# Decoder stack of scan, cross, MoE, rotary, box-attention and tanh chain sublayers

A Trainium2 kernel in raw Bass, and a series of changes to it. Each change is traced through the code, then its result is given.

The activations stay in `k.x` as eight tiles of 128 rows, and `decoder` runs one phase after another, each with one instruction stream per engine inside its own block. The sublayer phases normalise `k.x` on the Vector engine, transpose it through PSUM on the tensor engine, copy it to `k.zT`, compute, and add their result back into `k.x`. Inside a phase semaphores carry the hand-overs: producers attach `then_inc` to the instruction, consumers use `wait_ge`, and `Link` makes an engine wait for its own previous instruction. `box_phase` follows a static plan whose items take turns in PSUM slots, while the Pool engine builds five rows of `sums` for each batch and the sync engine streams `pairs` into two buffers. `chain_phase` adds the last tanh term and `store_phase` writes `k.x` to the output.

## The inputs

The reference program's inputs, by name, type and shape:

~~~text
x: float32 [4, 256, 128]
ctx_1024: float32 [4, 256, 128]
fside_BxSx4_0: float32 [4, 256, 4]
L0_attn_A: float32 [128, 128]
L0_attn_Bm: float32 [128, 128]
L0_attn_W_imp: float32 [128, 128]
L0_attn_W_ctx: float32 [128, 128]
L0_xattn_Wq: float32 [128, 128]
L0_xattn_bq: float32 [128]
L0_xattn_Wk: float32 [128, 128]
L0_xattn_bk: float32 [128]
L0_xattn_Wv: float32 [128, 128]
L0_xattn_bv: float32 [128]
L0_xattn_Wo: float32 [128, 128]
L0_xattn_bo: float32 [128]
L0_ffn_gate_w: float32 [128, 8]
L0_ffn_w1: float32 [8, 128, 512]
L0_ffn_w2: float32 [8, 512, 128]
L1_attn_w_q: float32 [128, 128]
L1_attn_w_k: float32 [128, 128]
L1_attn_w_v: float32 [128, 128]
L1_attn_w_o: float32 [128, 128]
L1_xattn_Wq: float32 [1024, 128]
L1_xattn_bq: float32 [1024]
L1_xattn_Wk: float32 [1024, 128]
L1_xattn_bk: float32 [1024]
L1_xattn_Wv: float32 [1024, 128]
L1_xattn_bv: float32 [1024]
L1_xattn_Wo: float32 [128, 1024]
L1_xattn_bo: float32 [128]
L1_xattn_Wg: float32 [16, 8]
L1_xattn_bg: float32 [16]
L1_ffn_weight: float32 [128, 128]
L1_ffn_aux_weight1: float32 [128, 128]
L1_ffn_aux_weight2: float32 [128, 128]
L1_ffn_bias: float32 [128]
~~~

## The kernel

This version passes the check below. Parts that the changes do not touch are left out, as marked.

~~~python
from contextlib import ExitStack
from types import SimpleNamespace
import concourse.bass as bass
import numpy as np
from concourse import mybir
F32 = mybir.dt.float32
BF16 = mybir.dt.bfloat16
I32 = mybir.dt.int32
ALU = mybir.AluOpType
ACT = mybir.ActivationFunctionType
AX_X = mybir.AxisListType.X
B, S, D = 4, 256, 128
T = B * S
P = 128
NT = T // P
KB = S // P
H = 16
HD = D // H
G = 4
NG = H // G
HS = P // G
E, F = 8, 512
FC = F // P
DK = 64
NC = H * DK // P
EPS = 1e-5
RSQRT_GUESS = float(0x5F3759DF)
WEIGHTS = [("A", P), ("A_T", P), ("Bm", P), ("W_ctx_T", P), ("wq0", NG * P), ("wk0", NG * P),
           ("wv0", P), ("wo0", P), ("gate", E), ("wq1", P), ("wk1", P), ("wv1", P), ("wo1", P),
           ("ffn1", P), ("ffn2", P), ("ffn3", P), ("bq0", NG), ("bk0", 2 * NG), ("bq2", NC), ("bk2", NC)]
WIDE = [("wq2", H * DK), ("wk2", H * DK), ("wv2", H * DK), ("wo2", H * DK)]
ROWS = [("bv0", D), ("bo0", D), ("bo2", D), ("ffn_b", D), ("bv2", H * DK)]
CONSTS = [("ident", P), ("cos", KB * P), ("sin", KB * P), ("rank", E)]
def columns(parts):
    at, out = 0, {}
    for name, n in parts:
        out[name] = slice(at, at + n)
        at += n
    return out, at
W_AT, W_COLS = columns(WEIGHTS)
WIDE_AT, WIDE_COLS = columns(WIDE)
ROW_AT, ROW_COLS = columns(ROWS)
CONST_AT, CONST_COLS = columns(CONSTS)
class Link:
    def __init__(self, eng, sem):
        self.eng, self.sem, self.n = eng, sem, 0
    def __call__(self, ins):
        self.n += 1
        ins.then_inc(self.sem, 1)
        self.eng.wait_ge(self.sem, self.n)
def half(t4):
    return slice(t4 * 512, t4 * 512 + 512)
def tile(t):
    return slice(t * P, t * P + P)
def norm_sems(k, name):
    return SimpleNamespace(**{n: k.sem(f"{name}_{n}") for n in (
        "norm_step", "z_ready", "zT_in_psum", "zT_lo", "zT_hi")})
def norm_vector(dve, k, s):
    step = Link(dve, s.norm_step)
    for t in range(NT):
        ins = dve.bn_stats(k.stats[:, t, :], k.x[:, t, :])
    step(ins)
    for t in range(NT):
        ins = dve.bn_aggr(k.mv[:, t, :], k.stats[:, t, :])
    step(ins)
    step(dve.tensor_scalar(k.var[:, :], k.mv[:, :, 1], EPS, None, ALU.add))
    step(dve.tensor_scalar(k.rstd[:, :].bitcast(I32), k.var[:, :].bitcast(I32), -0.5, RSQRT_GUESS,
                           ALU.mult, ALU.add))
    for _ in range(3):
        step(dve.tensor_tensor(k.newton[:, :], k.rstd[:, :], k.rstd[:, :], ALU.mult))
        step(dve.scalar_tensor_tensor(out=k.newton[:, :], in0=k.newton[:, :], scalar=-0.5, in1=k.var[:, :],
                                      op0=ALU.mult, op1=ALU.mult))
        step(dve.scalar_tensor_tensor(out=k.rstd[:, :], in0=k.newton[:, :], scalar=1.5, in1=k.rstd[:, :],
                                      op0=ALU.add, op1=ALU.mult))
    for t in range(NT):
        dve.tensor_scalar(k.z[:, t, :], k.x[:, t, :], k.mv[:, t, 0:1], k.rstd[:, t:t + 1],
                          ALU.subtract, ALU.mult).then_inc(s.z_ready, 1)
    dve.wait_ge(s.zT_in_psum, NT // 2)
    dve.tensor_copy(k.zT[:, half(0)], k.ps[:, 0, :]).then_inc(s.zT_lo, 1)
def norm_tensor(pe, k, s):
    for t in range(NT):
        pe.wait_ge(s.z_ready, t + 1)
        pe.transpose(k.ps[:, t // 4, tile(t % 4)], k.z[:, t, :], k.ident).then_inc(s.zT_in_psum, 1)
def norm_scalar(act, k, s):
    act.wait_ge(s.zT_in_psum, NT)
    act.activation(k.zT[:, half(1)], k.ps[:, 1, :], ACT.Copy).then_inc(s.zT_hi, 1)
def wait_zT(eng, s):
    eng.wait_ge(s.zT_lo, 1)
    eng.wait_ge(s.zT_hi, 1)
def load_phase(nc, k, ins):
    with nc.Block() as block:
        @block.sync
        def _(sp):
            sp.dma_start(k.x[:, :, :], ins["x"].rearrange("(t p) d -> p t d", p=P)).then_inc(k.x_loaded, 16)
            sp.dma_start(k.const[:, :], ins["const"]).then_inc(k.const_loaded, 16)
            sp.dma_start(k.weights[:, :], ins["weights"]).then_inc(k.weights_loaded, 16)
            sp.dma_start(k.ctxT[:, :], ins["ctx_T"]).then_inc(k.ctx_loaded, 16)
            sp.dma_start(k.rows[:, :], ins["rows"].partition_broadcast(P)).then_inc(k.rows_loaded, 16)
            sp.dma_start(k.wide[:, :], ins["wide"]).then_inc(k.wide_loaded, 16)
LEVELS = S.bit_length() - 1
def scan_phase(nc, k):
# ... lines 102 to 108 left out
    W = k.w
    with ExitStack() as ctx:
        powers = ctx.enter_context(nc.sbuf_tensor("powers", [P, LEVELS, 2, P], F32))
        hs = ctx.enter_context(nc.sbuf_tensor("scan_h", [P, T], F32))
# ... lines 113 to 118 left out
        def _(dve):
            dve.wait_ge(k.x_loaded, 16)
            norm_vector(dve, k, s)
            for level in range(1, LEVELS):
                dve.wait_ge(power_step, level)
                dve.tensor_copy(powers[:, level, 0, :], k.ps[:, 6, 0:P]).then_inc(power_dve, 1)
            for level in range(LEVELS + 1):
                dve.wait_ge(level_done[0], level + 1)
                dve.tensor_copy(hs[:, half(0)], k.ps[:, 2, :]).then_inc(copied[0], 1)
            dve.wait_ge(out_ready, 1)
            dve.tensor_tensor(k.x[:, 0:4, :], k.x[:, 0:4, :], k.ps[:, 4, :].rearrange("p (t d) -> p t d", d=D), ALU.add)
            dve.wait_ge(out_ready, 2)
            dve.tensor_tensor(k.x[:, 4:8, :], k.x[:, 4:8, :], k.ps[:, 5, :].rearrange("p (t d) -> p t d", d=D), ALU.add)
        @block.scalar
        def _(act):
            norm_scalar(act, k, s)
            for level in range(1, LEVELS):
                act.wait_ge(power_step, level)
                act.activation(powers[:, level, 1, :], k.ps[:, 7, 0:P], ACT.Copy).then_inc(power_act, 1)
            for level in range(LEVELS + 1):
                act.wait_ge(level_done[1], level + 1)
                act.activation(hs[:, half(1)], k.ps[:, 3, :], ACT.Copy).then_inc(copied[1], 1)
        @block.tensor
        def _(pe):
            pe.wait_ge(k.const_loaded, 16)
            norm_tensor(pe, k, s)
            pe.wait_ge(k.weights_loaded, 16)
            def square(level):
                if level > 1:
# ... lines 148 to 168 left out
                    mm.then_inc(level_done[i], 1)
            for i in range(2):
                pe.wait_ge(copied[i], LEVELS + 1)
                for t in range(4):
                    mm = pe.matmul(k.ps[:, 4 + i, tile(t)], hs[:, tile(4 * i + t)], W["W_ctx_T"],
                                   start=True, stop=True)
                mm.then_inc(out_ready, 1)
def narrow_sems(k, name):
    s = norm_sems(k, name)
    for n in ("proj_ready", "bias_added", "q_copied", "k_copied", "v_copied", "scores_ready", "max_ready", "maxT_ready",
              "q_shifted", "scoresT_ready", "exp_ready", "pv_ready", "pv_copied", "outT_ready", "mix_step",
              "diff_ready", "mix_weights", "att_ready", "attT_ready", "attT_lo", "attT_hi", "out_ready", "prep"):
        s.__dict__[n] = k.sem(f"{name}_{n}")
    return s
def narrow_buffers(nc, ctx, sublayer):
    def sb(name, shape):
        return ctx.enter_context(nc.sbuf_tensor(f"{sublayer}_{name}", shape, F32))
    n = SimpleNamespace()
    n.q = sb("q", [P, NG, T])
    n.k = sb("k", [P, NG, T])
    n.v = sb("v", [P, NT, H, HS])
    n.top = sb("top", [P, NT, NG, P])
    n.e = sb("e", [P, 2, G, 2, S])
    n.oT = sb("oT", [P, 2, NG, KB, S])
    n.att = sb("att", [P, NT, D])
    n.tmp = sb("products", [P, 2, NG, G, HD])
    n.mw = sb("block_weights", [P, NT, 2, H])
    n.mf = sb("factors", [P, 2, H])
    n.mt = sb("mix_tmp", [P, 2, H])
    n.ml = sb("mix_sum", [P, H])
    return n
def slot_heads(i):
    return [(g, gi) for g in (2 * (i % 2), 2 * (i % 2) + 1) for gi in (i // 2 % 2 * 2, i // 2 % 2 * 2 + 1)]
def first_pass_tensor(pe, k, n, s):
    def shift(t):
        pe.wait_ge(s.max_ready, NG * (t + 1))
        if t >= 2:
            pe.wait_ge(s.q_shifted, t - 1)
        for gi in range(NG):
            mm = pe.transpose(k.ps[:, 4 + t % 2, tile(gi)], n.top[:, t, gi, :], k.ident)
        mm.then_inc(s.maxT_ready, 1)
    for t in range(NT):
        b = t // KB
        for i in range(4 * t, 4 * t + 4):
            if i >= 2:
                pe.wait_ge(s.max_ready, i - 1)
            for g, gi in slot_heads(i):
                rows = slice(HS * g, HS * g + HS)
                mm = pe.matmul(k.ps[:, g, (gi % 2) * S:(gi % 2) * S + S],
                               n.q[rows, gi, tile(t)], n.k[rows, gi, b * S:b * S + S], start=True, stop=True)
            mm.then_inc(s.scores_ready, 1)
        if t >= 1:
            shift(t - 1)
    shift(NT - 1)
def first_pass_vector(dve, k, n, s, kinds):
    def shift(t):
        dve.wait_ge(s.maxT_ready, t + 1)
        dve.tensor_tensor(n.q[:, :, tile(t)], n.q[:, :, tile(t)],
                          k.ps[:, 4 + t % 2, :].rearrange("p (g c) -> p g c", c=P), ALU.subtract)\
           .then_inc(s.q_shifted, 1)
    for t in range(NT):
        for i in range(4 * t, 4 * t + 4):
            dve.wait_ge(s.scores_ready, i + 1)
            place, group = slot_heads(i)[0]
            top = n.top[:, t, group:group + 2, :].rearrange("p a (g c) -> p g a c", g=G)[
                :, place:place + 2, :, HD:HD + kinds]
            scores = k.ps[:, place:place + 2, :].rearrange("p g (a j c) -> p g a j c", a=2, j=kinds)
            dve.tensor_reduce(top, scores, AX_X, ALU.max).then_inc(s.max_ready, 1)
        if t >= 1:
            shift(t - 1)
    shift(NT - 1)
def second_pass_tensor(pe, k, n, s, kinds):
    def scores(j):
        b, kb = j // 8, j // 2 % 2
        if j >= 2:
            pe.wait_ge(s.exp_ready, j - 1)
        for g, gi in slot_heads(j // 4 * 2 + j % 2):
            rows = slice(HS * g, HS * g + HS)
            mm = pe.matmul(k.ps[:, g, (gi % 2) * S:(gi % 2) * S + S],
                           n.k[rows, gi, tile(b * KB + kb)], n.q[rows, gi, b * S:b * S + S], start=True, stop=True)
        mm.then_inc(s.scoresT_ready, 1)
    def values(r):
        b, pair, kb = r // 4, r // 2 % 2, r % 2
        pe.wait_ge(s.exp_ready, 2 * (r + 1))
        if kb == 0 and r >= 2:
            pe.wait_ge(s.pv_copied, r // 2)
        at = kb * S if kinds == 2 else 0
        for i in range(2):
            for g in range(G):
                mm = pe.matmul(k.ps[HS * g:HS * g + HS, 4 + i, at:at + S], n.v[:, b * KB + kb, G * (2 * pair + i) + g, :],
                               n.e[:, r % 2, g, i, :], start=(kb == 0 or kinds == 2), stop=(kb == 1 or kinds == 2),
                               skip_group_check=True)
        mm.then_inc(s.pv_ready, 1)
    def turn(b):
        pe.wait_ge(s.pv_copied, 2 * (b + 1))
        for i in range(KB):
            t = b * KB + i
            if t >= 1:
                pe.wait_ge(s.att_ready, t)
            for gi in range(NG):
                for kd in range(kinds):
                    mm = pe.transpose(k.ps[:, 6 + gi // 2, ((gi % 2) * 2 + kd) * P:((gi % 2) * 2 + kd) * P + P],
                                      n.oT[:, b % 2, gi, kd, tile(i)], k.ident)
            mm.then_inc(s.outT_ready, 1)
    rounds = B * 4
    pe.wait_ge(s.q_shifted, NT)
    for r in range(rounds):
        scores(2 * r)
# ... lines 277 to 283 left out
def second_pass_scalar(act, k, n, s, scale):
    for j in range(B * NG * KB):
        r, places = j // 2, slice(2 * (j % 2), 2 * (j % 2) + 2)
        act.wait_ge(s.scoresT_ready, j + 1)
        if r >= 2:
            act.wait_ge(s.pv_ready, r - 1)
# ... lines 290 to 354 left out
def row_over_tiles(k, name, tiles):
    return k.rows[:, ROW_AT[name]].unsqueeze(1).broadcast_to([P, tiles, D])
# ... lines 357 to 367 left out
def cross_phase(nc, k):
    s = narrow_sems(k, "cross")
    W = k.w
# ... lines 371 to 375 left out
        def _(pool):
            pool.memset(n.v[:, :, :, HD:HS], 0.0).then_inc(s.prep, 1)
            pool.wait_ge(s.prep, 1)
            pool.memset(n.v[:, :, :, HD:HD + 1], 1.0).then_inc(s.prep, 1)
            pool.memset(n.top[:, :, :, :], 0.0).then_inc(s.prep, 1)
        @block.vector
        def _(dve):
            dve.wait_ge(k.rows_loaded, 16)
            copy_values(dve, k, n, s, 5, 0, "bv0")
            norm_vector(dve, k, s)
            for i in range(NG * 2):
                dve.wait_ge(s.proj_ready, 2 + 2 * NG + i + 1)
                dve.tensor_scalar(n.q[:, i // 2, half(i % 2)], k.ps[:, 5 + i % 3, :],
                                  W["bq0"][:, i // 2:i // 2 + 1], None, ALU.add).then_inc(s.q_copied, 1)
            dve.wait_ge(s.prep, 3)
            first_pass_vector(dve, k, n, s, 2)
            step = Link(dve, s.diff_ready)
            m = n.top[:, :, :, :].rearrange("p t a (h c) -> p t (a h) c", h=G)
            step(dve.tensor_tensor(n.mw[:, :, 0, :], m[:, :, :, HD], m[:, :, :, HD + 1], ALU.subtract))
            step(dve.tensor_scalar(n.mw[:, :, 1, :], n.mw[:, :, 0, :], -1.0, 0.0, ALU.mult, ALU.min))
            step(dve.tensor_scalar(n.mw[:, :, 0, :], n.mw[:, :, 0, :], 0.0, None, ALU.min))
            dve.tensor_tensor(k.x[:, :, :], k.x[:, :, :], row_over_tiles(k, "bo0", NT), ALU.add).then_inc(s.bias_added, 1)
            second_pass_vector(dve, k, n, s, 2)
            dve.wait_ge(s.bias_added, 1)
            project_vector(dve, k, s)
        @block.scalar
        def _(act):
            act.wait_ge(k.weights_loaded, 16)
            for i in range(NG * 2):
                act.wait_ge(s.proj_ready, 2 + i + 1)
                for kb in range(KB):
                    src = k.ps[:, 2 + i % 3, :].rearrange("p (b c d) -> p b c d", c=KB, d=P)[:, :, kb, :]
                    dst = n.k[:, i // 2, half(i % 2)].rearrange("p (b c d) -> p b c d", c=KB, d=P)[:, :, kb, :]
                    ins = act.activation(dst, src, ACT.Identity, bias=W["bk0"][:, 2 * (i // 2) + kb:2 * (i // 2) + kb + 1])
                ins.then_inc(s.k_copied, 1)
            norm_scalar(act, k, s)
            act.wait_ge(s.diff_ready, 3)
            act.activation(n.mw[:, :, :, :], n.mw[:, :, :, :], ACT.Exp, scale=scale).then_inc(s.mix_weights, 1)
            second_pass_scalar(act, k, n, s, scale)
            project_scalar(act, k, s)
# ... lines 416 to 440 left out
def moe_phase(nc, k, ins):
# ... lines 442 to 451 left out
    with ExitStack() as ctx:
        def sb(name, shape):
            return ctx.enter_context(nc.sbuf_tensor(name, shape, F32))
# ... lines 455 to 465 left out
        def _(sp):
            sp.dma_start(w1[:, :, :], ins["w1"].rearrange("e d f -> d e f")).then_inc(loaded, 16)
            sp.dma_start(w2[:, :, :, :], ins["w2"].rearrange("e (c p) d -> p e c d", p=P)).then_inc(loaded, 16)
# ... lines 469 to 503 left out
        def _(act):
            norm_scalar(act, k, s)
            act.wait_ge(gap_ready, 1)
            act.activation(c4[:, :], c3[:, :], ACT.Exp).then_inc(gap_exp, 1)
            for i in range(E * 2 * FC):
                e, c, part = i // (2 * FC), i // 2 % FC, i % 2
                act.wait_ge(hidden_ready, i + 1)
                if e >= 2:
                    act.wait_ge(expert_ready, (e - 1) * NT)
                act.activation(h[:, e % 2, c, half(part)], k.ps[:, 4 + i % 4, :], ACT.Gelu_apprx_tanh)\
                   .then_inc(gelu_done, 1)
# ... lines 515 to 544 left out
def rotary_phase(nc, k):
# ... lines 546 to 551 left out
    W = k.w
# ... lines 553 to 558 left out
        def _(pool):
            pool.memset(n.e[:, :, :, :, :], 0.0).then_inc(s.prep, 1)
            pool.memset(n.oT[:, :, :, :, :], 0.0).then_inc(s.prep, 1)
            pool.wait_ge(s.prep, 2)
            pool.memset(kp[:, :, :, HD:HD + 1], 1.0).then_inc(s.prep, 1)
            pool.memset(n.v[:, :, :, HD:HS], 0.0).then_inc(s.prep, 1)
            pool.wait_ge(s.prep, 4)
            pool.memset(n.v[:, :, :, HD:HD + 1], 1.0).then_inc(s.prep, 1)
            pool.memset(n.top[:, :, :, :], 0.0).then_inc(s.prep, 1)
# ... lines 568 to 604 left out
        def _(act):
            norm_scalar(act, k, s)
            for t in range(NT):
                act.wait_ge(k_turned, t + 1)
                act.activation(n.k[:, :, tile(t)], k.ps[:, 6 + t % 2, :].rearrange("p (g c) -> p g c", c=P), ACT.Copy)\
                   .then_inc(s.k_copied, 1)
            second_pass_scalar(act, k, n, s, HD ** -0.5)
            project_scalar(act, k, s)
# ... lines 613 to 641 left out
QG = 16
NQ = S // QG
NPAIR = 4
RPAIR = NPAIR * QG
RSUM = 5
ROUND = 1.5 * 2.0 ** 23
TWO_PI_HI = 6.28125
TWO_PI_LO = float(2.0 * np.pi - 6.28125)
BELOW_PI = 3.1415925
U = DK + 1
def box_prep_phase(nc, k, ins):
# ... lines 653 to 670 left out
    with ExitStack() as ctx:
        def sb(name, shape):
            return ctx.enter_context(nc.sbuf_tensor(name, shape, F32))
# ... lines 674 to 687 left out
        def _(sp):
            sp.dma_start(rows[:, :, :], ins["box_rows"].partition_broadcast(P)).then_inc(box_in, 16)
            sp.dma_start(own[:, :, :], ins["boxes"].rearrange("(t p) c -> p t c", p=P)).then_inc(box_in, 16)
            sp.dma_start(ends[r5, :, :], ins["box_ends"]).then_inc(box_in, 16)
            sp.dma_start(k.box5[r5, :], ins["box5"]).then_inc(box_in, 16)
            for t in range(NT):
                b, i = t // KB, t % KB
                sp.wait_ge(sine_done, b + 1)
                sp.wait_ge(features, b + 1)
                sp.dma_start(k.pairs[b, :, i * P:i * P + P, :].rearrange("f q m -> q f m"), feat[:, t, :, :])\
                  .then_inc(k.pairs_stored, 16)
            sp.wait_ge(k.pairs_stored, 16 * NT)
        @block.vector
        def _(dve):
# ... lines 702 to 710 left out
            for b in range(B):
                for t in range(KB * b, KB * b + KB):
                    for c in range(2):
                        ins_ = dve.tensor_scalar(d[:, t, c, :], ckey[:, c, b * S:b * S + S], cown[:, t, c:c + 1],
                                                 None, ALU.subtract)
                ins_.then_inc(apart, 1)
            five = Link(dve, size_step)
            five(dve.tensor_tensor(y5[r5, 0, :], ends[r5, 0, :], ends[r5, 1, :], ALU.subtract))
            dve.tensor_scalar(y5[r5, 0, :], y5[r5, 0, :], 1.0, None, ALU.add).then_inc(size_ready, 1)
            for b in range(B):
                dve.wait_ge(absolute, b + 1)
# ... lines 722 to 725 left out
            for form in range(2):
# ... lines 727 to 734 left out
                five(dve.tensor_scalar(t5[r5, form, :], t5[r5, form, :], phase, BELOW_PI, ALU.add, ALU.min))
                dve.tensor_scalar(t5[r5, form, :], t5[r5, form, :], -BELOW_PI, None, ALU.max).then_inc(size_angle, 1)
            angle = Link(dve, angle_step)
            for b in range(B):
# ... lines 739 to 748 left out
        @block.gpsimd
        def _(pool):
            step = Link(pool, k.sem("box_pool_step"))
            for b in range(B):
                pool.wait_ge(logged, b + 1)
                y, n = d[:, 2 * b:2 * b + 2, :, :], turns[:, 2 * b:2 * b + 2, :, :]
                step(pool.tensor_scalar(y, y, 100.0, None, ALU.mult))
                step(pool.tensor_scalar(n, y, float(1 / (2 * np.pi)), ROUND, ALU.mult, ALU.add))
                pool.tensor_scalar(n, n, ROUND, None, ALU.subtract).then_inc(turns_ready, 1)
        @block.scalar
        def _(act):
            for b in range(B):
                act.wait_ge(apart, b + 1)
                for t in range(KB * b, KB * b + KB):
                    for c in range(2):
                        ins_ = act.activation(d[:, t, c, :], d[:, t, c, :], ACT.Abs, scale=size[:, t, c:c + 1])
                ins_.then_inc(absolute, 1)
            act.wait_ge(size_ready, 1)
            act.activation(y5[r5, 0, :], y5[r5, 0, :], ACT.Ln).then_inc(size_log, 1)
            for b in range(B):
                act.wait_ge(clipped, b + 1)
                act.activation(d[:, 2 * b:2 * b + 2, :, :], d[:, 2 * b:2 * b + 2, :, :], ACT.Ln).then_inc(logged, 1)
            for form in range(2):
                act.wait_ge(size_angle, form + 1)
                act.activation(k.size_waves[r5, form, :], t5[r5, form, :], ACT.Sin).then_inc(size_sine, 1)
            for b in range(B):
                angle, n = d[:, 2 * b:2 * b + 2, :, :], turns[:, 2 * b:2 * b + 2, :, :]
                act.wait_ge(angle_ready, b + 1)
                act.activation(n, angle, ACT.Sin, scale=0.5).then_inc(half_sine_step, 1)
                act.activation(feat[:, 2 * b:2 * b + 2, 0:2, :], angle, ACT.Sin).then_inc(sine_done, 1)
                act.wait_ge(half_sine_step, b + 1)
                act.activation(n, n, ACT.Square).then_inc(half_sine, 1)
# ... lines 781 to 803 left out
            plan += [("X", b, 0, j) for j in range(4)]
            for j in range(4):
                plan += [("X", b, 1, j), ("G", b, 0, 2 * j), ("G", b, 0, 2 * j + 1)]
    return plan
PV_HEADS = [range(0, 6), range(6, 11), range(11, 16)]
SLOT_USERS = {"K": "act", "Q": "dve", "V": "dve", "S": "dve", "M": "dve", "X": "act", "T": "act", "O": "dve"}
def box_phase(nc, k, ins):
    s = norm_sems(k, "box")
    prep = k.sem("box_prep")
    sums_loaded = k.sem("box_weights_loaded")
    pairs_loaded = [k.sem(f"box_pairs_loaded_{i}") for i in range(2)]
    sums_step = k.sem("box_sums_step")
    sums_ready = k.sem("box_sums_ready")
    slot_ready = k.sem("box_slot_ready")
    slot_freed = {"act": k.sem("box_slot_freed_act"), "dve": k.sem("box_slot_freed_dve")}
    g_ready = k.sem("box_g_ready")
    g_used = k.sem("box_g_used")
    pv_ready = k.sem("box_pv_ready")
    pv_used = k.sem("box_pv_used")
# ... lines 823 to 831 left out
    def freed(item):
        user = SLOT_USERS[item[0]]
        return slot_freed[user], sum(SLOT_USERS[i[0]] == user for i in slots[:slot_at[item] + 1])
    with ExitStack() as ctx:
        def sb(name, shape, dt=F32):
            return ctx.enter_context(nc.sbuf_tensor(name, shape, dt))
# ... lines 838 to 842 left out
        top3 = sb("box_top3", [P, 2, 2, 64], BF16)
        top3T = sb("box_top3T", [P, S], BF16)
        minus = sb("box_minus", [P, H, P], BF16)
        identb = sb("box_identb", [P, P], BF16)
        e = sb("box_e", [P, 3, S, H])
        pairs = sb("box_pairs", [P, 2, NQ, P])
        sums = sb("box_sums", [P, S, H])
        sums2 = sb("box_sums2", [P, S, H])
        att = sb("box_att", [P, 2, H, DK])
        rden = sb("box_rden", [P, 2, 8])
        attT = sb("box_attT", [P, NC, P])
        block = ctx.enter_context(nc.Block())
        r5 = slice(RPAIR, RPAIR + RSUM)
        rows = RPAIR + RSUM
        def slot(item):
            return 2 * (slot_at[item] % 2)
        @block.sync
        def _(sp):
            sp.dma_start(minus[:, :, :], ins["minus"]).then_inc(sums_loaded, 16)
            sp.dma_start(identb[:, :], ins["identb"]).then_inc(sums_loaded, 16)
            sp.dma_start(sums[0:RPAIR, :, :].rearrange("p (n q) h -> p n (q h)", q=QG),
                         ins["wg_rows"].unsqueeze(1).broadcast_to([RPAIR, NQ, H * QG])).then_inc(sums_loaded, 16)
            sp.wait_ge(k.pairs_stored, 16 * NT)
            for u in range(B * KB):
                b, kb = u // KB, u % KB
                if u >= 2:
                    sp.wait_ge(g_ready, (u - 1) * NQ // 2)
                for f in range(NPAIR):
                    sp.dma_start(pairs[QG * f:QG * f + QG, u % 2, :, :],
                                 k.pairs[b, f, :, kb * P:kb * P + P].rearrange("(n q) m -> q n m", q=QG))\
                      .then_inc(pairs_loaded[u % 2], 16)
                sp.dma_start(pairs[r5, u % 2, :, :], k.size_waves[r5, 0, b * S + kb * P:b * S + kb * P + P].unsqueeze(1)
                             .broadcast_to([RSUM, NQ, P])).then_inc(pairs_loaded[u % 2], 16)
        @block.gpsimd
        def _(pool):
            pool.memset(v2[:, :, :, :, DK:U], 1.0).then_inc(prep, 1)
            pool.memset(top3[:, :, :, :], 0.0).then_inc(prep, 1)
            pool.wait_ge(prep, 2)
            step = Link(pool, sums_step)
            full = [RSUM, S, H]
            for b in range(B):
                if b >= 1:
                    pool.wait_ge(sums_ready, b)
                    pool.wait_ge(g_ready, b * NQ)
                for form, dst in ((0, sums[r5, :, :]), (1, sums2[r5, :, :])):
                    step(pool.tensor_tensor(dst, k.size_waves[r5, form, b * S:b * S + S].unsqueeze(2).broadcast_to(full),
                                            k.box5[r5, 4 + H * form:4 + H * form + H].unsqueeze(1)
                                            .broadcast_to(full), ALU.mult))
                pool.tensor_tensor(sums[r5, :, :], sums[r5, :, :], sums2[r5, :, :], ALU.add).then_inc(sums_ready, 1)
        @block.tensor
        def _(pe):
            norm_tensor(pe, k, s)
            wait_zT(pe, s)
            pe.wait_ge(k.wide_loaded, 16)
            pe.wait_ge(sums_loaded, 48)
            wq, wk, wv, wo = (k.wide[:, WIDE_AT[n]] for n in ("wq2", "wk2", "wv2", "wo2"))
            def wait_freed(item):
                pe.wait_ge(*freed(item))
            for item in plan:
                kind, b = item[:2]
                if kind in SLOT_USERS:
                    bank = slot(item)
                    if slot_at[item] >= 2:
                        wait_freed(slots[slot_at[item] - 2])
# ... lines 907 to 937 left out
                elif kind == "G":
                    n = g_at[item]
                    u = KB * b + item[2]
                    pe.wait_ge(pairs_loaded[u % 2], 16 * (NPAIR + 1) * (u // 2 + 1))
                    pe.wait_ge(sums_ready, b + 1)
                    if n >= 2:
                        pe.wait_ge(g_used, n - 1)
# ... lines 945 to 949 left out
                elif kind == "P":
# ... lines 951 to 953 left out
                    if n >= 2:
                        pe.wait_ge(pv_used, n - 1)
                    for j, h in enumerate(PV_HEADS[item[3]]):
                        for kb in range(KB):
                            mm = pe.matmul(k.ps[:, 6 + n % 2, j * U:j * U + U],
                                           e[:, (KB * b + kb) % 3, tile(item[2]), h],
                                           v2[:, b % 2, kb, h, :], start=(kb == 0), stop=(kb == KB - 1))
                    mm.then_inc(pv_ready, 1)
                elif kind == "T":
                    pe.wait_ge(pv_used, pv_at[("P", b, item[2], 2)] + 1)
                    for c in range(NC):
                        mm = pe.transpose(k.ps[:, bank + c // 4, tile(c % 4)], att[:, item[2], 2 * c:2 * c + 2, :],
                                          k.ident)
                elif kind == "O":
                    wait_freed(("T", b, item[2]))
                    for c in range(NC):
                        mm = pe.matmul(k.ps[:, bank, 0:D], attT[:, c, :], wo[:, tile(c)], start=(c == 0),
                                       stop=(c == NC - 1))
                if kind in SLOT_USERS:
                    mm.then_inc(slot_ready, 1)
        @block.scalar
        def _(act):
            norm_scalar(act, k, s)
            for item in plan:
                kind, b = item[:2]
                if SLOT_USERS.get(kind) != "act":
                    continue
                act.wait_ge(slot_ready, slot_at[item] + 1)
                bank = slot(item)
                if kind == "K":
                    for j in range(4):
                        c = 4 * item[2] + j
                        ins_ = act.activation(k2[:, c, :], k.ps[:, bank + j // 2, j % 2 * S:j % 2 * S + S], ACT.Identity,
                                              bias=k.w["bk2"][:, c:c + 1])
                elif kind == "X":
                    for par in range(2):
                        ins_ = act.activation(
                            e[:, (KB * b + item[2]) % 3, :, 4 * item[3] + par:4 * item[3] + 4:2].rearrange("p q h -> p h q"),
                            k.ps[:, bank + par, :].rearrange("p (h q) -> p h q", h=2), ACT.Exp, scale=DK ** -0.5)
                else:
                    ins_ = act.activation(attT[:, :, :].rearrange("p (a c) t -> p a (c t)", a=2),
                                          k.ps[:, bank:bank + 2, :], ACT.Copy)
                ins_.then_inc(slot_freed["act"], 1)
        @block.vector
        def _(dve):
            norm_vector(dve, k, s)
            dve.wait_ge(prep, 2)
            split = Link(dve, split_step)
            pvl = Link(dve, pv_step)
            dve.wait_ge(s.zT_hi, 1)
            dve.tensor_tensor(k.x[:, :, :], k.x[:, :, :], row_over_tiles(k, "bo2", NT), ALU.add).then_inc(x_step, 1)
            dve.wait_ge(x_step, 1)
            for item in plan:
# ... lines 1007 to 1033 left out
                    dve.wait_ge(*freed(("X", b, item[2], 3)))
                    dve.scalar_tensor_tensor(out=part, in0=k.ps[:, 4 + n % 2, :], scalar=1e-6, in1=part, op0=ALU.max,
                                             op1=ALU.mult).then_inc(g_used, 1)
                elif kind == "P":
                    n = pv_at[item]
                    heads = PV_HEADS[item[3]]
                    m = len(heads)
                    dve.wait_ge(pv_ready, n + 1)
                    o = k.ps[:, 6 + n % 2, 0:m * U].rearrange("p (h c) -> p h c", c=U)
                    if n >= 2:
                        dve.wait_ge(pv_used, n - 1)
                    pvl(dve.reciprocal(rden[:, n % 2, 0:m], o[:, :, DK]))
                    dve.tensor_tensor(att[:, item[2], heads[0]:heads[0] + m, :], o[:, :, 0:DK],
                                      rden[:, n % 2, 0:m].unsqueeze(2).broadcast_to([P, m, DK]), ALU.mult).then_inc(pv_used, 1)
                if SLOT_USERS.get(kind) == "dve":
                    ins_.then_inc(slot_freed["dve"], 1)
                if kind == "S" and item[2:] == (KB - 1, 3):
                    dve.wait_ge(*freed(item))
                    m2 = top[:, KB * b:KB * b + KB, :]
                    def put(j, src):
                        for side in range(2):
                            i_ = dve.tensor_copy(top3[:, :, side, H * j:H * j + H], src)
                        split(i_)
# ... lines 1057 to 1059 left out
                    for j in range(2):
                        split(dve.tensor_tensor(rest[:, :, :], m2 if j == 0 else rest[:, :, :],
                                                top3[:, :, 0, H * j:H * j + H], ALU.subtract))
                        if j == 0:
                            put(1, rest[:, :, :])
                    for side in range(2):
                        i_ = dve.tensor_copy(top3[:, :, side, 2 * H:3 * H], rest[:, :, :])
                    i_.then_inc(max_split, 1)
def box_arrays(a):
    import ml_dtypes
    boxes = a["fside_BxSx4_0"].reshape(T, 4)
    lo_x, lo_y, hi_x, hi_y = boxes.T
    zero = np.zeros(T, np.float32)
    wg, bg = a["L1_xattn_Wg"], a["L1_xattn_bg"]
    quarters = np.array([[0.25, 0.0, 0.25, 0.0, 0.25], [0.0, -0.25, 0.0, -0.25, 0.25]], np.float32)
    box5 = np.zeros((RSUM, 4 + 2 * H), np.float32)
    for form in range(2):
        box5[:, 2 * form] = quarters[form]
        box5[:, 2 * form + 1] = quarters[form] * np.float32(2 * np.pi)
    box5[0:2, 4:4 + H], box5[2:4, 4:4 + H] = wg[:, 6], wg[:, 7]
    box5[0:2, 4 + H:], box5[2:4, 4 + H:], box5[4, 4 + H:] = wg[:, 2], wg[:, 3], bg
    wg_rows = np.zeros((NPAIR, QG, QG, H), np.float32)
    for f, col in enumerate((0, 1, 4, 5)):
        for q in range(QG):
            wg_rows[f, q, q, :] = wg[:, col]
    minus = np.zeros((2, DK, H, P), ml_dtypes.bfloat16)
    for h in range(H):
        minus[:, h:3 * H:H, h, :] = -1.0
    return {
        "boxes": boxes, "box_rows": np.ascontiguousarray(boxes.T), "box5": box5,
        "box_ends": np.ascontiguousarray(np.stack([np.stack([hi_x, hi_x, hi_y, hi_y, zero]),
                                                   np.stack([lo_x, lo_x, lo_y, lo_y, zero])], 1)),
        "wg_rows": wg_rows.reshape(RPAIR, H * QG), "minus": minus.reshape(P, H, P),
        "identb": np.eye(P, dtype=ml_dtypes.bfloat16),
    }
def chain_phase(nc, k):
    s = norm_sems(k, "chain")
    turned = [k.sem(f"chain_product_{i}") for i in range(2)]
    copied_lo = k.sem("chain_copied_lo")
    copied_hi = k.sem("chain_copied_hi")
    last_ready = k.sem("chain_last_ready")
    biased = k.sem("chain_biased")
    tanh_done = k.sem("chain_tanh_done")
    W = k.w
    with ExitStack() as ctx:
        a = ctx.enter_context(nc.sbuf_tensor("chain_a", [P, T], F32))
        b = ctx.enter_context(nc.sbuf_tensor("chain_b", [P, T], F32))
        block = ctx.enter_context(nc.Block())
        bufs = (a, b)
        @block.vector
        def _(dve):
            norm_vector(dve, k, s)
            for j in range(2):
                dve.wait_ge(turned[0], j + 1)
                dve.tensor_copy(bufs[j][:, half(0)], k.ps[:, 2 + 2 * j, :]).then_inc(copied_lo, 1)
            for i in range(2):
                dve.wait_ge(last_ready, i + 1)
                dve.tensor_tensor(k.z[:, 4 * i:4 * i + 4, :], k.ps[:, 6 + i, :].rearrange("p (t d) -> p t d", d=D),
                                  row_over_tiles(k, "ffn_b", 4), ALU.add).then_inc(biased, 1)
            for i in range(2):
                dve.wait_ge(tanh_done, i + 1)
                dve.tensor_tensor(k.x[:, 4 * i:4 * i + 4, :], k.x[:, 4 * i:4 * i + 4, :],
                                  k.z[:, 4 * i:4 * i + 4, :], ALU.add).then_inc(k.x_final, 1)
        @block.scalar
        def _(act):
            norm_scalar(act, k, s)
            for j in range(2):
                act.wait_ge(turned[1], j + 1)
                act.activation(bufs[j][:, half(1)], k.ps[:, 3 + 2 * j, :], ACT.Copy).then_inc(copied_hi, 1)
            for i in range(2):
                act.wait_ge(biased, i + 1)
                act.activation(k.z[:, 4 * i:4 * i + 4, :], k.z[:, 4 * i:4 * i + 4, :], ACT.Tanh).then_inc(tanh_done, 1)
        @block.tensor
        def _(pe):
            norm_tensor(pe, k, s)
            wait_zT(pe, s)
            for i in range(2):
                pe.matmul(k.ps[:, 2 + i, :], W["ffn1"], k.zT[:, half(i)], start=True, stop=True).then_inc(turned[i], 1)
            for i in range(2):
                pe.wait_ge((copied_lo, copied_hi)[i], 1)
                pe.matmul(k.ps[:, 4 + i, :], W["ffn2"], a[:, half(i)], start=True, stop=True).then_inc(turned[i], 1)
            for i in range(2):
                pe.wait_ge((copied_lo, copied_hi)[i], 2)
                for t in range(4):
                    mm = pe.matmul(k.ps[:, 6 + i, tile(t)], b[:, tile(4 * i + t)], W["ffn3"], start=True, stop=True)
                mm.then_inc(last_ready, 1)
def store_phase(nc, k, out):
    stored = k.sem("stored")
    with nc.Block() as block:
        @block.sync
        def _(sp):
            sp.dma_start(out.rearrange("(t p) d -> p t d", p=P), k.x[:, :, :]).then_inc(stored, 16)
            sp.wait_ge(stored, 16)
def decoder(nc, ins, out):
    with ExitStack() as ctx:
        def sb(name, shape, dt=F32):
            return ctx.enter_context(nc.sbuf_tensor(name, shape, dt))
        k = SimpleNamespace()
        k.sem = lambda name: ctx.enter_context(nc.semaphore(name))
        k.ps = ctx.enter_context(nc.psum_tensor("ps", [P, 8, 512], F32))
        k.x = sb("x", [P, NT, D])
        k.z = sb("z", [P, NT, D])
        k.zT = sb("zT", [P, T])
        k.ctxT = sb("ctxT", [P, T])
        k.stats = sb("stats", [P, NT, 6])
        k.mv = sb("mv", [P, NT, 2])
        k.var = sb("var", [P, NT])
# ... lines 1167 to 1169 left out
        k.ident = k.const[:, CONST_AT["ident"]]
        k.weights = sb("weights", [P, W_COLS])
        k.w = {n: k.weights[:, c] for n, c in W_AT.items()}
        k.wide = sb("wide", [P, WIDE_COLS])
        k.rows = sb("rows", [P, ROW_COLS])
        k.box5 = sb("box5", [P, 4 + 2 * H])
        k.size_waves = sb("size_waves", [P, 2, T])
        k.pairs = nc.dram_tensor("pair_features", (B, NPAIR, S, S), F32).ap()
        k.pairs_stored = k.sem("box_pairs_stored")
        for n in ("x_loaded", "const_loaded", "weights_loaded", "ctx_loaded", "rows_loaded", "wide_loaded", "x_final"):
            k.__dict__[n] = k.sem(n)
        load_phase(nc, k, ins)
        box_prep_phase(nc, k, ins)
        scan_phase(nc, k)
        cross_phase(nc, k)
        moe_phase(nc, k, ins)
        rotary_phase(nc, k)
        box_phase(nc, k, ins)
        chain_phase(nc, k)
        store_phase(nc, k, out)
def heads_apart(w):
    out = np.zeros((w.shape[0], H, HS), np.float32)
    out[:, :, :HD] = w.reshape(-1, H, HD)
    return out.reshape(w.shape[0], H * HS)
def group_columns(bias, flags):
    out = np.zeros((NG, len(flags), G, HS), np.float32)
    out[:, :, :, :HD] = bias.reshape(NG, 1, G, HD)
    for i, rows in enumerate(flags):
        for r in rows:
            out[:, i, :, HD + r] = 1.0
    return np.ascontiguousarray(out.reshape(NG * len(flags), P).T)
def kernel(**inputs):
# ... lines 1202 to 1206 left out
    cos = np.tile(np.repeat(np.cos(pos), 2, 1), (1, H)).astype(np.float32)
    sin = np.tile(np.stack([-np.sin(pos), np.sin(pos)], -1).reshape(S, HD), (1, H)).astype(np.float32)
    parts = {
# ... lines 1210 to 1222 left out
        "rank": np.tile(np.arange(E, 0, -1, dtype=np.float32), (P, 1)),
    }
    def pack(names, axis=1):
        return np.ascontiguousarray(np.concatenate([parts[n] for n, _ in names], axis))
    arrays = {
        "x": a["x"].reshape(T, D), "ctx_T": np.ascontiguousarray(a["ctx_1024"].reshape(T, D).T),
        "const": pack(CONSTS), "weights": pack(WEIGHTS), "wide": pack(WIDE), "rows": pack(ROWS, 0),
        "w1": a["L0_ffn_w1"], "w2": a["L0_ffn_w2"],
    }
    arrays.update(box_arrays(a))
    nc = _bacc.Bacc("TRN2", target_bir_lowering=False, num_devices=1)
    ins = {n: nc.dram_tensor(f"in_{n}", v.shape, mybir.dt.from_np(v.dtype), kind="ExternalInput").ap()
           for n, v in arrays.items()}
    out = nc.dram_tensor("out", (T, D), F32, kind="ExternalOutput").ap()
    decoder(nc, ins, out)
    r = _run(nc, [{f"in_{n}": v for n, v in arrays.items()}], core_ids=[0])
    return np.asarray(r.results[0]["out"]).reshape(B, S, D)
~~~

## The check

Each version is built for the chip and then run in the instruction-level simulator with its race detector on. The run must end, and the outputs must be finite and agree with the reference within bounds. A version can fail by a data race (a PSUM bank conflict among them), a semaphore race, a deadlock, NaN or inf, wrong values, a read of memory that it has not written, or a refusal by the build. The simulator fills memory that was never written with NaN and refuses most reads of bytes that still belong to an earlier tile.

## Change 1, to the kernel above

~~~diff
--- before.py
+++ after.py
@@ -882,12 +882,12 @@
             full = [RSUM, S, H]
             for b in range(B):
                 if b >= 1:
-                    pool.wait_ge(sums_ready, b)
                     pool.wait_ge(g_ready, b * NQ)
                 for form, dst in ((0, sums[r5, :, :]), (1, sums2[r5, :, :])):
-                    step(pool.tensor_tensor(dst, k.size_waves[r5, form, b * S:b * S + S].unsqueeze(2).broadcast_to(full),
-                                            k.box5[r5, 4 + H * form:4 + H * form + H].unsqueeze(1)
-                                            .broadcast_to(full), ALU.mult))
+                    ins_ = pool.tensor_tensor(dst, k.size_waves[r5, form, b * S:b * S + S].unsqueeze(2).broadcast_to(full),
+                                              k.box5[r5, 4 + H * form:4 + H * form + H].unsqueeze(1)
+                                              .broadcast_to(full), ALU.mult)
+                step(ins_)
                 pool.tensor_tensor(sums[r5, :, :], sums[r5, :, :], sums2[r5, :, :], ALU.add).then_inc(sums_ready, 1)
         @block.tensor
         def _(pe):
~~~

The change drops the Pool wait on `sums_ready` at the start of each later batch and steps `sums_step` once per pair of multiplies, after the one into `sums2`. Two things are to be checked: whether the multiply into `sums[r5, :, :]` is ordered before the add that reads it, and whether each batch's multiply into `sums2` is ordered after the previous batch's add has read it.

In each batch the Pool queue receives three instructions: the multiply into `sums[r5, :, :]`, the multiply into `sums2[r5, :, :]` and the add. `step(ins_)` stands after the inner loop, so its increment is on the second multiply, and Pool waits for it before the add. All three cover the same 5 partitions from 64 on, so one Q7 core serves them. The Trainium skill, in "GPSIMD Engine Reference", has a core start an instruction only when its share of the one before is finished. The second multiply's completion therefore covers the first.

For `b >= 1` Pool still waits `g_ready >= b * NQ`, with `NQ` equal to 16. The sync engine's `(u - 1) * NQ // 2` counts 8 `"G"` items per key block, so 16 per batch. Earlier batches supply only 16(b-1), so the count needs items of batch b-1. Each of those passed `pe.wait_ge(sums_ready, b + 1)` for its own batch, which the add of batch b-1 satisfies on completion. The chain add, `sums_ready`, `"G"` item, `g_ready` puts both new multiplies behind the old add.

Verdict: it passes the check.

Result: the version passed the check.

## Change 2, to the kernel above

This one passes the check and is taken as given; a later change starts from it.

~~~diff
--- before.py
+++ after.py
@@ -41,6 +41,8 @@
 WIDE_AT, WIDE_COLS = columns(WIDE)
 ROW_AT, ROW_COLS = columns(ROWS)
 CONST_AT, CONST_COLS = columns(CONSTS)
+class Parts:
+    pass
 class Link:
     def __init__(self, eng, sem):
         self.eng, self.sem, self.n = eng, sem, 0
@@ -53,8 +55,13 @@
 def tile(t):
     return slice(t * P, t * P + P)
 def norm_sems(k, name):
-    return SimpleNamespace(**{n: k.sem(f"{name}_{n}") for n in (
-        "norm_step", "z_ready", "zT_in_psum", "zT_lo", "zT_hi")})
+    s = Parts()
+    s.norm_step = k.sem(f"{name}_norm_step")
+    s.z_ready = k.sem(f"{name}_z_ready")
+    s.zT_in_psum = k.sem(f"{name}_zT_in_psum")
+    s.zT_lo = k.sem(f"{name}_zT_lo")
+    s.zT_hi = k.sem(f"{name}_zT_hi")
+    return s
 def norm_vector(dve, k, s):
     step = Link(dve, s.norm_step)
     for t in range(NT):
~~~

## Change 3, on top of change 2

~~~diff
--- before.py
+++ after.py
@@ -1,5 +1,4 @@
 from contextlib import ExitStack
-from types import SimpleNamespace
 import concourse.bass as bass
 import numpy as np
 from concourse import mybir
@@ -182,15 +181,34 @@
                 mm.then_inc(out_ready, 1)
 def narrow_sems(k, name):
     s = norm_sems(k, name)
-    for n in ("proj_ready", "bias_added", "q_copied", "k_copied", "v_copied", "scores_ready", "max_ready", "maxT_ready",
-              "q_shifted", "scoresT_ready", "exp_ready", "pv_ready", "pv_copied", "outT_ready", "mix_step",
-              "diff_ready", "mix_weights", "att_ready", "attT_ready", "attT_lo", "attT_hi", "out_ready", "prep"):
-        s.__dict__[n] = k.sem(f"{name}_{n}")
+    s.proj_ready = k.sem(f"{name}_proj_ready")
+    s.bias_added = k.sem(f"{name}_bias_added")
+    s.q_copied = k.sem(f"{name}_q_copied")
+    s.k_copied = k.sem(f"{name}_k_copied")
+    s.v_copied = k.sem(f"{name}_v_copied")
+    s.scores_ready = k.sem(f"{name}_scores_ready")
+    s.max_ready = k.sem(f"{name}_max_ready")
+    s.maxT_ready = k.sem(f"{name}_maxT_ready")
+    s.q_shifted = k.sem(f"{name}_q_shifted")
+    s.scoresT_ready = k.sem(f"{name}_scoresT_ready")
+    s.exp_ready = k.sem(f"{name}_exp_ready")
+    s.pv_ready = k.sem(f"{name}_pv_ready")
+    s.pv_copied = k.sem(f"{name}_pv_copied")
+    s.outT_ready = k.sem(f"{name}_outT_ready")
+    s.mix_step = k.sem(f"{name}_mix_step")
+    s.diff_ready = k.sem(f"{name}_diff_ready")
+    s.mix_weights = k.sem(f"{name}_mix_weights")
+    s.att_ready = k.sem(f"{name}_att_ready")
+    s.attT_ready = k.sem(f"{name}_attT_ready")
+    s.attT_lo = k.sem(f"{name}_attT_lo")
+    s.attT_hi = k.sem(f"{name}_attT_hi")
+    s.out_ready = k.sem(f"{name}_out_ready")
+    s.prep = k.sem(f"{name}_prep")
     return s
 def narrow_buffers(nc, ctx, sublayer):
     def sb(name, shape):
         return ctx.enter_context(nc.sbuf_tensor(f"{sublayer}_{name}", shape, F32))
-    n = SimpleNamespace()
+    n = Parts()
     n.q = sb("q", [P, NG, T])
     n.k = sb("k", [P, NG, T])
     n.v = sb("v", [P, NT, H, HS])
@@ -817,6 +835,8 @@
 def box_phase(nc, k, ins):
     s = norm_sems(k, "box")
     prep = k.sem("box_prep")
+    minus_loaded = k.sem("box_minus_loaded")
+    consts_cast = k.sem("box_consts_cast")
     sums_loaded = k.sem("box_weights_loaded")
     pairs_loaded = [k.sem(f"box_pairs_loaded_{i}") for i in range(2)]
     sums_step = k.sem("box_sums_step")
@@ -865,8 +885,7 @@
             return 2 * (slot_at[item] % 2)
         @block.sync
         def _(sp):
-            sp.dma_start(minus[:, :, :], ins["minus"]).then_inc(sums_loaded, 16)
-            sp.dma_start(identb[:, :], ins["identb"]).then_inc(sums_loaded, 16)
+            sp.dma_start(e[:, 0, 0:P, :], ins["minus"]).then_inc(minus_loaded, 16)
             sp.dma_start(sums[0:RPAIR, :, :].rearrange("p (n q) h -> p n (q h)", q=QG),
                          ins["wg_rows"].unsqueeze(1).broadcast_to([RPAIR, NQ, H * QG])).then_inc(sums_loaded, 16)
             sp.wait_ge(k.pairs_stored, 16 * NT)
@@ -1073,7 +1092,6 @@
                         i_ = dve.tensor_copy(top3[:, :, side, 2 * H:3 * H], rest[:, :, :])
                     i_.then_inc(max_split, 1)
 def box_arrays(a):
-    import ml_dtypes
     boxes = a["fside_BxSx4_0"].reshape(T, 4)
     lo_x, lo_y, hi_x, hi_y = boxes.T
     zero = np.zeros(T, np.float32)
@@ -1089,7 +1107,7 @@
     for f, col in enumerate((0, 1, 4, 5)):
         for q in range(QG):
             wg_rows[f, q, q, :] = wg[:, col]
-    minus = np.zeros((2, DK, H, P), ml_dtypes.bfloat16)
+    minus = np.zeros((2, DK, H, P), np.float32)
     for h in range(H):
         minus[:, h:3 * H:H, h, :] = -1.0
     return {
@@ -1097,7 +1115,6 @@
         "box_ends": np.ascontiguousarray(np.stack([np.stack([hi_x, hi_x, hi_y, hi_y, zero]),
                                                    np.stack([lo_x, lo_x, lo_y, lo_y, zero])], 1)),
         "wg_rows": wg_rows.reshape(RPAIR, H * QG), "minus": minus.reshape(P, H, P),
-        "identb": np.eye(P, dtype=ml_dtypes.bfloat16),
     }
 def chain_phase(nc, k):
     s = norm_sems(k, "chain")
@@ -1161,7 +1178,7 @@
     with ExitStack() as ctx:
         def sb(name, shape, dt=F32):
             return ctx.enter_context(nc.sbuf_tensor(name, shape, dt))
-        k = SimpleNamespace()
+        k = Parts()
         k.sem = lambda name: ctx.enter_context(nc.semaphore(name))
         k.ps = ctx.enter_context(nc.psum_tensor("ps", [P, 8, 512], F32))
         k.x = sb("x", [P, NT, D])
@@ -1183,8 +1200,13 @@
         k.size_waves = sb("size_waves", [P, 2, T])
         k.pairs = nc.dram_tensor("pair_features", (B, NPAIR, S, S), F32).ap()
         k.pairs_stored = k.sem("box_pairs_stored")
-        for n in ("x_loaded", "const_loaded", "weights_loaded", "ctx_loaded", "rows_loaded", "wide_loaded", "x_final"):
-            k.__dict__[n] = k.sem(n)
+        k.x_loaded = k.sem("x_loaded")
+        k.const_loaded = k.sem("const_loaded")
+        k.weights_loaded = k.sem("weights_loaded")
+        k.ctx_loaded = k.sem("ctx_loaded")
+        k.rows_loaded = k.sem("rows_loaded")
+        k.wide_loaded = k.sem("wide_loaded")
+        k.x_final = k.sem("x_final")
         load_phase(nc, k, ins)
         box_prep_phase(nc, k, ins)
         scan_phase(nc, k)
~~~

The change replaces `SimpleNamespace` by `Parts`, spells out semaphore creation, loads a float32 `minus` array into `e`, and removes the loads of the `minus` and `identb` buffers. Two things are to be checked: whether `minus` and `identb` are written before the tensor engine reads them, and whether `sums_loaded` reaches the 48 that the tensor engine waits for.

The diff removes the two `sp.dma_start` calls that fill `minus` and `identb`. The added DMA puts the float32 array into `e[:, 0, 0:P, :]` and raises `minus_loaded`. The diff attaches no wait to that semaphore, and neither an increment nor a wait to `consts_cast`. It moves nothing from `e` into `minus`, so both buffers have lost their writers. That is one fault, but the tensor engine meets another before it can read them.

In the version it starts from, three DMAs raise `sums_loaded`: 3 × 16 = 48. Now only the load of `sums[0:RPAIR, :, :]` does, so the count stops at 16. `pe.wait_ge(sums_loaded, 48)` stands before `for item in plan`, so the tensor engine parks there for good.

No plan item runs, so `slot_ready` and `g_ready` stay at 0. The sync engine stops at u = 2, waiting `g_ready >= 8`. Pool passes `sums_ready >= 1` and stops at b = 1, waiting `g_ready >= 16`. The sync engine's remaining DMAs would raise only `pairs_loaded`. Nothing is left that raises `sums_loaded`: a deadlock.

Verdict: it deadlocks.

Result: the version deadlocked.

~~~text
DeadlockException: Deadlock detected!
simulate(): machine quiescent with 67 timeline(s) still parked — deadlock:
  core 0 I-3820: parked on SemWait { wait: SyncWait { sync_type: semaphore, id: 231, ant_name: Some("box_g_ready"), wait_mode: sem_ge_imm, wait_value: Some(8), wait_reg: None }, receive_overhead_ns: 0 }
  core 0 I-3867: parked on SemWait { wait: SyncWait { sync_type: semaphore, id: 231, ant_name: Some("box_g_ready"), wait_mode: sem_ge_imm, wait_value: Some(16), wait_reg: None }, receive_overhead_ns: 35 }
  core 0 I-3869: parked on DeviceAcquire { device: Engine { engine: Pool, component: WAIT_STAGE }, role: OTHER, parts: DeviceParts { mask: 65535, mode: 0 } }
  core 0 I-3871: parked on DeviceAcquire { device: Engine { engine: Pool, component: WAIT_STAGE }, role: OTHER, parts: DeviceParts { mask: 65535, mode: 0 } }
[cut]
~~~

## Change 4, to the kernel above

~~~diff
--- before.py
+++ after.py
@@ -849,7 +849,7 @@
         sums = sb("box_sums", [P, S, H])
         sums2 = sb("box_sums2", [P, S, H])
         att = sb("box_att", [P, 2, H, DK])
-        rden = sb("box_rden", [P, 2, 8])
+        rden = sb("box_rden", [P, 8])
         attT = sb("box_attT", [P, NC, P])
         block = ctx.enter_context(nc.Block())
         r5 = slice(RPAIR, RPAIR + RSUM)
@@ -1040,11 +1040,9 @@
                     m = len(heads)
                     dve.wait_ge(pv_ready, n + 1)
                     o = k.ps[:, 6 + n % 2, 0:m * U].rearrange("p (h c) -> p h c", c=U)
-                    if n >= 2:
-                        dve.wait_ge(pv_used, n - 1)
-                    pvl(dve.reciprocal(rden[:, n % 2, 0:m], o[:, :, DK]))
+                    pvl(dve.reciprocal(rden[:, 0:m], o[:, :, DK]))
                     dve.tensor_tensor(att[:, item[2], heads[0]:heads[0] + m, :], o[:, :, 0:DK],
-                                      rden[:, n % 2, 0:m].unsqueeze(2).broadcast_to([P, m, DK]), ALU.mult).then_inc(pv_used, 1)
+                                      rden[:, 0:m].unsqueeze(2).broadcast_to([P, m, DK]), ALU.mult).then_inc(pv_used, 1)
                 if SLOT_USERS.get(kind) == "dve":
                     ins_.then_inc(slot_freed["dve"], 1)
                 if kind == "S" and item[2:] == (KB - 1, 3):
@@ -1179,14 +1177,15 @@
         for n in ("x_loaded", "const_loaded", "weights_loaded", "ctx_loaded", "rows_loaded", "wide_loaded", "x_final"):
             k.__dict__[n] = k.sem(n)
         load_phase(nc, k, ins)
-        box_prep_phase(nc, k, ins)
+        if STOP >= 4: box_prep_phase(nc, k, ins)
         scan_phase(nc, k)
-        cross_phase(nc, k)
-        moe_phase(nc, k, ins)
-        rotary_phase(nc, k)
-        box_phase(nc, k, ins)
-        chain_phase(nc, k)
+        if STOP >= 1: cross_phase(nc, k)
+        if STOP >= 2: moe_phase(nc, k, ins)
+        if STOP >= 3: rotary_phase(nc, k)
+        if STOP >= 4: box_phase(nc, k, ins)
+        if STOP >= 5: chain_phase(nc, k)
         store_phase(nc, k, out)
+STOP = 4
 def heads_apart(w):
     out = np.zeros((w.shape[0], H, HS), np.float32)
     out[:, :, :HD] = w.reshape(-1, H, HD)
@@ -1229,7 +1228,7 @@
         "const": pack(CONSTS), "weights": pack(WEIGHTS), "wide": pack(WIDE), "rows": pack(ROWS, 0),
         "w1": a["L0_ffn_w1"], "w2": a["L0_ffn_w2"],
     }
-    arrays.update(box_arrays(a))
+    if STOP >= 4: arrays.update(box_arrays(a))
     nc = _bacc.Bacc("TRN2", target_bir_lowering=False, num_devices=1)
     ins = {n: nc.dram_tensor(f"in_{n}", v.shape, mybir.dt.from_np(v.dtype), kind="ExternalInput").ap()
            for n, v in arrays.items()}
~~~

The change makes `rden` a single buffer, removes the Vector wait on `pv_used` before the reciprocal, and gates the phases and `box_arrays` by `STOP`, set to 4. Two things are to be checked: whether each reciprocal into `rden` is ordered after the previous multiply has read it, and whether `k.x` at `store_phase` holds the result that the reference expects.

`rden` is now `[P, 8]`, and every `"P"` item writes `rden[:, 0:m]` from column 0, with `m` equal to 6 or 5. The reciprocal is stepped by `pvl`, which orders it before the multiply of its own item. That multiply reads `rden` and raises `pv_used`. The next item's reciprocal is issued behind `dve.wait_ge(pv_ready, n + 1)` alone in that branch. For n = 1 this is `pv_ready >= 2`, and the tensor engine's second `"P"` item does not wait for `pv_used`, because its wait stands under `if n >= 2:`.

So the reciprocal of item 1 overwrites at least five columns that the multiply of item 0 reads, with only the first reciprocal known complete. The Trainium skill, in "VectorE: DVE Perf Modes", calls the drain between operations a start-to-start gap and no fence, so queue order is no substitute. This is a race on `rden`.

`STOP` is bound before `kernel` is called, and 4 skips `chain_phase`, so `k.x` is stored without its tanh term. That second fault would show only in the comparison of outputs, after the race in `box_phase`.

Verdict: it fails with a data race.

Result: the version failed with a data race.

~~~text
RaceCondition: Single-core race (core 0)
WRITE(box_rden) without proper synchronization with prior op READ(box_rden) which is DVE instruction #635, but this WRITE is only synchronized with DVE instructions through #634.
Prior Instruction I-5699 : DVE TensorTensor wait:S[box_pv_step]>=1 out=[dt.float32@box_att_set:[[2048, 128], [1, 384]]] in=[dt.float32@ps_set+3072:[[4096, 128], [65, 6], [1, 64]], dt.float32@box_rden_set:[[8, 128], [1, 6], [0, 64]]] op=AluOpType.mult  update:S[box_pv_used]++1
Current Instruction I-5703 : DVE Reciprocal wait:S[box_pv_ready]>=2 out=[dt.float32@box_rden_set:[[8, 128], [1, 5]]] in=[dt.float32@ps_set+3648:[[4096, 128], [65, 5]]]  update:S[box_pv_step]++1
~~~
